# Record staging and hyperedge-weight fill moved from the vector engine to GpSimd, and the order of the scalar engine's last set-up steps

A Trainium2 kernel in raw Bass, reviewed for correctness before it was run.

## The reference

~~~python
import numpy as np
import jax
import jax.numpy as jnp
def _softmax(x, axis=-1):
    return jax.nn.softmax(x, axis=axis)
def _gelu(x):
    return jax.nn.gelu(x, approximate=True)
def _silu(x):
    return jax.nn.silu(x)
def _sigmoid(x):
    return jax.nn.sigmoid(x)
def _layernorm(x, axis=-1, eps=1e-05):
    m = jnp.mean(x, axis=axis, keepdims=True)
    v = jnp.var(x, axis=axis, keepdims=True)
    return (x - m) / jnp.sqrt(v + eps)
def _scatter_add(tgt, idx, src, axis=0):
    return tgt.at[idx].add(src)
def _segment_sum(src, seg, n):
    return jax.ops.segment_sum(src, seg, n)
kernel_name = 'mk_gnn_preln_d4_gnn_r64_33214a'
def setup_inputs(seed: int=0):
    np.random.seed(seed)
    _w = jnp.asarray
    def _rec_inputs():
        import jax
        import jax.numpy as jnp
        _gk = jax.random.key(seed)
        x = -0.0003713 + 1 * jax.random.normal(jax.random.fold_in(_gk, 1), (100000, 128), jnp.float32)
        src = jax.random.randint(jax.random.fold_in(_gk, 2), (25000,), 0, 100000, jnp.int32)
        dst = jnp.minimum((100000 * jax.random.uniform(jax.random.fold_in(_gk, 3), (25000,)) ** 2.0).astype(jnp.int32), 99999)
        _o = jnp.argsort(dst, stable=True)
        src = src[_o]
        dst = dst[_o]
        edge_attr_4 = -0.00166765 + 0.999426 * jax.random.normal(jax.random.fold_in(_gk, 12), (25000, 4), jnp.float32)
        edge_attr_8 = -0.00016606 + 0.999594 * jax.random.normal(jax.random.fold_in(_gk, 13), (25000, 8), jnp.float32)
        edge_type_8 = jax.random.randint(jax.random.fold_in(_gk, 15), (25000,), 0, 8, jnp.int32)
        edge_weight = jax.random.uniform(jax.random.fold_in(_gk, 16), (25000,), jnp.float32, 0.0, 1)
        node_vec1 = 0.00192408 + 1.00201 * jax.random.normal(jax.random.fold_in(_gk, 17), (100000, 1), jnp.float32)
        node_vec1_n2 = 0.00192408 + 1.00201 * jax.random.normal(jax.random.fold_in(_gk, 18), (100000, 1), jnp.float32)
        return (x, src, dst, edge_attr_4, edge_attr_8, edge_type_8, edge_weight, node_vec1, node_vec1_n2)
    x, src, dst, edge_attr_4, edge_attr_8, edge_type_8, edge_weight, node_vec1, node_vec1_n2 = _rec_inputs()
    def _L0_gnn_setup():
        import jax, jax.numpy as jnp
        import numpy as np
        N_NODES = 100000
        N_EDGES = 50000
        D_IN = 128
        D_OUT = 128
        key = jax.random.key(seed)
        k1, k2, k3, k4, k5, k6 = jax.random.split(key, 6)
        inputs = jax.random.normal(k1, (N_NODES, D_IN), dtype=jnp.float32)
        edge_row = jax.random.randint(k2, (N_EDGES,), 0, N_NODES, dtype=jnp.int32)
        edge_col = jax.random.randint(k3, (N_EDGES,), 0, N_NODES, dtype=jnp.int32)
        edge_weight = jax.random.uniform(k4, (N_EDGES,), dtype=jnp.float32)
        limit = float(np.sqrt(6.0 / (D_IN + D_OUT)))
        weight = jax.random.uniform(k5, (D_IN, D_OUT), minval=-limit, maxval=limit, dtype=jnp.float32)
        bias = jnp.zeros((D_OUT,), dtype=jnp.float32)
        return {'inputs': inputs, 'edge_row': edge_row, 'edge_col': edge_col, 'edge_weight': edge_weight, 'weight': weight, 'bias': bias}
    _L0_gnn_all = _L0_gnn_setup()
    _L0_gnn_in = {k: v for k, v in _L0_gnn_all.items() if k in ('weight', 'bias')}
    del _L0_gnn_all
    def _L1_gnn_setup():
        import jax, jax.numpy as jnp
        import numpy as np
        N = 100000
        E = 25000
        D = 128
        H = 4
        C = D // H
        def leaky(x, slope):
            return jnp.where(x >= 0, x, slope * x)
        key = jax.random.key(seed)
        ks = jax.random.split(key, 12)
        s = 1.0 / np.sqrt(D)
        return {'x': jax.random.normal(ks[0], (N, D), jnp.float32), 'edge_index': jax.random.randint(ks[1], (2, E), 0, N, jnp.int32), 'edge_type': jax.random.randint(ks[2], (E,), 0, 8, jnp.int32), 'W1': jax.random.normal(ks[3], (D, D), jnp.float32) * s, 'b1': jnp.zeros((D,), jnp.float32), 'Wg': jax.random.normal(ks[4], (D, D), jnp.float32) * s, 'att_src': jax.random.normal(ks[5], (1, H, C), jnp.float32) * s, 'att_dst': jax.random.normal(ks[6], (1, H, C), jnp.float32) * s, 'bias_g': jnp.zeros((D,), jnp.float32), 'W2': jax.random.normal(ks[7], (D, D), jnp.float32) * s, 'b2': jnp.zeros((D,), jnp.float32)}
    _L1_gnn_all = _L1_gnn_setup()
    _L1_gnn_in = {k: v for k, v in _L1_gnn_all.items() if k in ('W1', 'b1', 'Wg', 'att_src', 'att_dst', 'bias_g', 'W2', 'b2')}
    del _L1_gnn_all
    def _L2_gnn_setup():
        import jax, jax.numpy as jnp
        import numpy as np
        from jax.ops import segment_sum
        N = 100000
        M = 20000
        E = 25000
        D_IN = 128
        D_OUT = 128
        key = jax.random.key(seed)
        k1, k2, k3, k4, k5, k6 = jax.random.split(key, 6)
        x = jax.random.normal(k1, (N, D_IN), dtype=jnp.float32)
        node_idx = jax.random.randint(k2, (E,), 0, N)
        he_idx = jax.random.randint(k3, (E,), 0, M)
        hyperedge_index = jnp.stack([node_idx, he_idx], axis=0)
        hyperedge_weight = jax.random.uniform(k4, (M,), dtype=jnp.float32)
        W = jax.random.normal(k5, (D_OUT, D_IN), dtype=jnp.float32) / np.sqrt(D_IN)
        b = jax.random.normal(k6, (D_OUT,), dtype=jnp.float32) * 0.01
        return {'x': x, 'hyperedge_index': hyperedge_index, 'hyperedge_weight': hyperedge_weight, 'W': W, 'b': b}
    _L2_gnn_all = _L2_gnn_setup()
    _L2_gnn_in = {k: v for k, v in _L2_gnn_all.items() if k in ('hyperedge_weight', 'W', 'b')}
    del _L2_gnn_all
    def _L3_gnn_setup():
        import jax, jax.numpy as jnp
        import numpy as np
        N = 25000
        E = 6250
        MUL = 32
        NSC = 8
        HID = 64
        WNUM = 4 * MUL
        NUM_NEIGH = 16.0
        INV_SQRT3 = 1.0 / np.sqrt(3.0)
        key = jax.random.key(seed)
        ks = jax.random.split(key, 13)
        return {'node_input': jax.random.normal(ks[0], (N, 4 * MUL), jnp.float32), 'node_attr_input': jax.random.normal(ks[1], (N, 1), jnp.float32), 'node_attr_output': jax.random.normal(ks[2], (N, 1), jnp.float32), 'edge_src': jax.random.randint(ks[3], (E,), 0, N), 'edge_dst': jax.random.randint(ks[4], (E,), 0, N), 'edge_attr': jax.random.normal(ks[5], (E, 4), jnp.float32), 'edge_scalar_attr': jax.random.normal(ks[6], (E, NSC), jnp.float32), 'w1_s': jax.random.normal(ks[7], (MUL, MUL), jnp.float32), 'w1_v': jax.random.normal(ks[8], (MUL, MUL), jnp.float32), 'Wfc1': jax.random.normal(ks[9], (NSC, HID), jnp.float32), 'Wfc2': jax.random.normal(ks[10], (HID, WNUM), jnp.float32), 'w2_s': jax.random.normal(ks[11], (2, MUL, MUL), jnp.float32), 'w2_v': jax.random.normal(ks[12], (2, MUL, MUL), jnp.float32)}
    _L3_gnn_all = _L3_gnn_setup()
    _L3_gnn_in = {k: v for k, v in _L3_gnn_all.items() if k in ('w1_s', 'w1_v', 'Wfc1', 'Wfc2', 'w2_s', 'w2_v')}
    del _L3_gnn_all
    return {'x': x, 'src': src, 'dst': dst, 'edge_attr_4': edge_attr_4, 'edge_attr_8': edge_attr_8, 'edge_type_8': edge_type_8, 'edge_weight': edge_weight, 'node_vec1': node_vec1, 'node_vec1_n2': node_vec1_n2, 'L0_gnn_weight': _L0_gnn_in['weight'], 'L0_gnn_bias': _L0_gnn_in['bias'], 'L1_gnn_W1': _L1_gnn_in['W1'], 'L1_gnn_b1': _L1_gnn_in['b1'], 'L1_gnn_Wg': _L1_gnn_in['Wg'], 'L1_gnn_att_src': _L1_gnn_in['att_src'], 'L1_gnn_att_dst': _L1_gnn_in['att_dst'], 'L1_gnn_bias_g': _L1_gnn_in['bias_g'], 'L1_gnn_W2': _L1_gnn_in['W2'], 'L1_gnn_b2': _L1_gnn_in['b2'], 'L2_gnn_hyperedge_weight': _L2_gnn_in['hyperedge_weight'], 'L2_gnn_W': _L2_gnn_in['W'], 'L2_gnn_b': _L2_gnn_in['b'], 'L3_gnn_w1_s': _L3_gnn_in['w1_s'], 'L3_gnn_w1_v': _L3_gnn_in['w1_v'], 'L3_gnn_Wfc1': _L3_gnn_in['Wfc1'], 'L3_gnn_Wfc2': _L3_gnn_in['Wfc2'], 'L3_gnn_w2_s': _L3_gnn_in['w2_s'], 'L3_gnn_w2_v': _L3_gnn_in['w2_v']}
def reference(x, src, dst, edge_attr_4, edge_attr_8, edge_type_8, edge_weight, node_vec1, node_vec1_n2, L0_gnn_weight, L0_gnn_bias, L1_gnn_W1, L1_gnn_b1, L1_gnn_Wg, L1_gnn_att_src, L1_gnn_att_dst, L1_gnn_bias_g, L1_gnn_W2, L1_gnn_b2, L2_gnn_hyperedge_weight, L2_gnn_W, L2_gnn_b, L3_gnn_w1_s, L3_gnn_w1_v, L3_gnn_Wfc1, L3_gnn_Wfc2, L3_gnn_w2_s, L3_gnn_w2_v):
    import jax
    import jax.numpy as jnp
    def _L0_gnn_ref(inputs, edge_row, edge_col, edge_weight, weight, bias):
        import jax, jax.numpy as jnp
        import numpy as np
        N_NODES = 100000
        N_EDGES = 50000
        D_IN = 128
        D_OUT = 128
        support = inputs @ weight
        messages = edge_weight[:, None] * support[edge_col]
        out = jax.ops.segment_sum(messages, edge_row, num_segments=N_NODES)
        return out + bias
    def _L1_gnn_ref(x, edge_index, edge_type, W1, b1, Wg, att_src, att_dst, bias_g, W2, b2):
        import jax, jax.numpy as jnp
        import numpy as np
        N = 100000
        E = 25000
        D = 128
        H = 4
        C = D // H
        def leaky(x, slope):
            return jnp.where(x >= 0, x, slope * x)
        x = leaky(x, 0.01) @ W1.T + b1
        h = (x @ Wg.T).reshape(N, H, C)
        a_src = jnp.sum(h * att_src, axis=-1)
        a_dst = jnp.sum(h * att_dst, axis=-1)
        src, dst = (edge_index[0], edge_index[1])
        alpha = leaky(a_src[src] + a_dst[dst], 0.2)
        amax = jax.ops.segment_max(alpha, dst, num_segments=N)
        amax = jnp.where(jnp.isfinite(amax), amax, 0.0)
        ex = jnp.exp(alpha - amax[dst])
        denom = jax.ops.segment_sum(ex, dst, num_segments=N)
        coeff = ex / (denom[dst] + 1e-16)
        msg = h[src] * coeff[:, :, None]
        out = jax.ops.segment_sum(msg, dst, num_segments=N)
        out = out.reshape(N, H * C) + bias_g
        out = leaky(out, 0.01) @ W2.T + b2
        return out
    def _L2_gnn_ref(x, hyperedge_index, hyperedge_weight, W, b):
        import jax, jax.numpy as jnp
        import numpy as np
        from jax.ops import segment_sum
        N = 100000
        M = 20000
        E = 25000
        D_IN = 128
        D_OUT = 128
        node_idx = hyperedge_index[0]
        he_idx = hyperedge_index[1]
        num_nodes = x.shape[0]
        num_he = hyperedge_weight.shape[0]
        d_e = segment_sum(jnp.ones_like(he_idx, dtype=x.dtype), he_idx, num_segments=num_he)
        d_e = jnp.clip(d_e, 1.0, None)
        d_v = segment_sum(hyperedge_weight[he_idx], node_idx, num_segments=num_nodes)
        d_v = jnp.clip(d_v, 1.0, None)
        d_v_inv_sqrt = d_v ** (-0.5)
        x_prime = x * d_v_inv_sqrt[:, None]
        he_feat = segment_sum(x_prime[node_idx], he_idx, num_segments=num_he)
        he_feat = he_feat * (hyperedge_weight / d_e)[:, None]
        out = segment_sum(he_feat[he_idx], node_idx, num_segments=num_nodes)
        out = out * d_v_inv_sqrt[:, None]
        return out @ W.T + b
    def _L3_gnn_ref(node_input, node_attr_input, node_attr_output, edge_src, edge_dst, edge_attr, edge_scalar_attr, w1_s, w1_v, Wfc1, Wfc2, w2_s, w2_v):
        import jax, jax.numpy as jnp
        import numpy as np
        N = 25000
        E = 6250
        MUL = 32
        NSC = 8
        HID = 64
        WNUM = 4 * MUL
        NUM_NEIGH = 16.0
        INV_SQRT3 = 1.0 / np.sqrt(3.0)
        n = node_input.shape[0]
        xs = node_input[:, :MUL]
        xv = node_input[:, MUL:].reshape(n, MUL, 3)
        a = node_attr_input[:, 0]
        inv1 = 1.0 / np.sqrt(MUL * 1.0)
        xs1 = jnp.einsum('nu,n,uw->nw', xs, a, w1_s) * inv1
        xv1 = jnp.einsum('nui,n,uw->nwi', xv, a, w1_v) * inv1
        h = jax.nn.silu(edge_scalar_attr @ Wfc1 * (1.0 / np.sqrt(NSC)))
        w = (h @ Wfc2 * (1.0 / np.sqrt(HID))).reshape(-1, 4, MUL)
        es = xs1[edge_src]
        ev = xv1[edge_src]
        ys = edge_attr[:, 0]
        yv = edge_attr[:, 1:4]
        m0 = w[:, 0] * es * ys[:, None]
        m3 = w[:, 3] * jnp.einsum('eui,ei->eu', ev, yv) * INV_SQRT3
        m1 = w[:, 1][:, :, None] * es[:, :, None] * yv[:, None, :]
        m2 = w[:, 2][:, :, None] * ev * ys[:, None, None]
        ne = m0.shape[0]
        edge_features = jnp.concatenate([m0, m3, m1.reshape(ne, 3 * MUL), m2.reshape(ne, 3 * MUL)], axis=1)
        mid = jax.ops.segment_sum(edge_features, edge_dst, num_segments=n)
        mid = mid / np.sqrt(NUM_NEIGH)
        b = node_attr_output[:, 0]
        inv2 = 1.0 / np.sqrt(2.0 * MUL)
        s0 = mid[:, :MUL]
        s1 = mid[:, MUL:2 * MUL]
        v1 = mid[:, 2 * MUL:2 * MUL + 3 * MUL].reshape(n, MUL, 3)
        v2 = mid[:, 2 * MUL + 3 * MUL:].reshape(n, MUL, 3)
        out_s = (jnp.einsum('nu,n,uw->nw', s0, b, w2_s[0]) + jnp.einsum('nu,n,uw->nw', s1, b, w2_s[1])) * inv2
        out_v = (jnp.einsum('nui,n,uw->nwi', v1, b, w2_v[0]) + jnp.einsum('nui,n,uw->nwi', v2, b, w2_v[1])) * inv2
        return jnp.concatenate([out_s, out_v.reshape(n, 3 * MUL)], axis=1)
    edge_index = jnp.stack([src, dst])
    h = jnp.maximum(_layernorm(x, axis=-1), 0.0)
    x = x + _L0_gnn_ref(h, src, dst, edge_weight, L0_gnn_weight, L0_gnn_bias)
    h = jnp.maximum(_layernorm(x, axis=-1), 0.0)
    x = x + _L1_gnn_ref(h, edge_index, edge_type_8, L1_gnn_W1, L1_gnn_b1, L1_gnn_Wg, L1_gnn_att_src, L1_gnn_att_dst, L1_gnn_bias_g, L1_gnn_W2, L1_gnn_b2)
    h = jnp.maximum(_layernorm(x, axis=-1), 0.0)
    x = x + _L2_gnn_ref(h, edge_index, L2_gnn_hyperedge_weight, L2_gnn_W, L2_gnn_b)
    h = jnp.maximum(_layernorm(x, axis=-1), 0.0)
    x = x + _L3_gnn_ref(h, node_vec1, node_vec1_n2, src, dst, edge_attr_4, edge_attr_8, L3_gnn_w1_s, L3_gnn_w1_v, L3_gnn_Wfc1, L3_gnn_Wfc2, L3_gnn_w2_s, L3_gnn_w2_v)
    return x
_drawn_inputs = setup_inputs
def setup_inputs(seed=0):
    import zlib
    import numpy as np
    out = dict(_drawn_inputs(seed))
    spreads = {'L0_gnn_bias': (0.0, 0.1),
     'L1_gnn_b1': (0.0, 0.282),
     'L1_gnn_bias_g': (0.0, 0.1),
     'L1_gnn_b2': (0.0, 0.1)}
    factors = {'L1_gnn_att_src': 7.991, 'L1_gnn_att_dst': 8.0, 'L2_gnn_b': 5.152}
    for name, (base, spread) in spreads.items():
        noise = np.random.default_rng([zlib.crc32(name.encode()), seed]).standard_normal(out[name].shape)
        drawn = base * np.exp(spread * noise) if base else spread * noise
        out[name] = jnp.asarray(drawn.astype(out[name].dtype))
    for name, factor in factors.items():
        out[name] = (out[name] * factor).astype(out[name].dtype)
    return out
~~~

## The kernel before

This version passed the check below.

Parts that the change does not touch are left out, as marked.

~~~python
import math
from contextlib import ExitStack
import concourse.bass as bass
from concourse import mybir
N, E, D = 100000, 25000, 128
M = 20000
H, C = 4, 32
MUL, NSC, HID = 32, 8, 64
P = 128
TILES = math.ceil(E / P)
EP = TILES * P
F = 256
LANES = EP // F
GROUP = 4
NG = TILES // GROUP
GE = GROUP * P
UNROLL = 4
ROW = 132
COL_A, COL_B, COL_HW, COL_DV = 128, 129, 130, 131
SPARE = UNROLL * GROUP * P
TABLE = N + 1 + SPARE
REC = 16
R_SRC, R_DST, R_W, R_LAST, R_A4, R_A8 = 0, 1, 2, 3, 4, 8
LOG = 15
MID = N // 2
WEIGHTS_AT = 3
RUNS_AT = 12
LEAST = 256
BIG_NUM = 1.0e30
EPS = 1e-5
PER_LANE = N // P
CHUNK = 11
NCHUNK = PER_LANE // CHUNK
LEFT = N - PER_LANE * P
DBUF = 5
POOL_STEPS = 5
STEPS = NCHUNK // DBUF
AHEAD = 3
SIGN = -2147483648
# ... lines 40 to 103 left out
def build_gnn(nc, x, src, dst, edge_attr_4, edge_attr_8, edge_weight, node_vec1, node_vec1_n2,
              L0_W, L0_b, W1, b1, Wg, att_src, att_dst, bias_g, W2, b2, hw, L2_W, L2_b,
              w1_s, w1_v, Wfc1, Wfc2, w2_s, w2_v, table):
    ALU = mybir.AluOpType
    ACT = mybir.ActivationFunctionType
    AX = mybir.AxisListType
    rec_raw = nc.dram_tensor("rec_raw", (EP, REC), fp32).ap()
    rec_d = nc.dram_tensor("rec_d", (EP, REC), fp32).ap()
    keys_dram = {k: nc.dram_tensor(f"keys_{k}", (EP + 2,), fp32).ap() for k in ("dst", "src")}
    flags_dram = {k: nc.dram_tensor(f"flags_{k}", (EP,), fp32).ap() for k in ("dst", "clip", "src")}
    he_dram = nc.dram_tensor("he", (EP, D), fp32).ap()
    w_dram = nc.dram_tensor("edge_w", (P, TILES * 2 * D), fp32).ap()
    ctx = ExitStack()
    with ctx:
        def sb(name, shape, dt=fp32):
            return ctx.enter_context(nc.sbuf_tensor(name, shape, dt))
        def sem(name):
            return ctx.enter_context(nc.semaphore(name))
        bank = [ctx.enter_context(nc.psum_tensor(f"bank{k}", [P, 512], fp32)) for k in range(8)]
        big = sb("big", [P, TILES * ROW])
        work = sb("work", [P, 14000])
        rec = sb("rec", [P, TILES * REC])
        rec_s = sb("rec_s", [P, TILES * 4])
        sc_s = sb("sc_s", [P, TILES * 4])
# ... lines 128 to 156 left out
        wv_st = sb("wv_st", [P, 3 * 32])
        rec_st = big[:, 0:4096]
        src_i, dst_i = big[:, 4096:4352].bitcast(i32), big[:, 4352:4608].bitcast(i32)
        wt_in, at4_in, at8_in = big[:, 4608:4864], big[:, 4864:5888], big[:, 5888:7936]
        lane_bufs = [big[:, 8192 + k * F:8192 + (k + 1) * F] for k in range(8)]
        sort_b, sort_a = lane_bufs[0:2], lane_bufs[2:4]
# ... lines 163 to 166 left out
        DB = 10496
        dense = [big[:, DB + k * CHUNK * ROW:DB + (k + 1) * CHUNK * ROW].rearrange("p (r c) -> p r c", c=ROW)
                 for k in range(DBUF)]
        NV = DB + DBUF * CHUNK * ROW
        nv1, nv2, nvh = (big[:, NV + k * PER_LANE:NV + (k + 1) * PER_LANE] for k in range(3))
        LB = NV + 3 * PER_LANE
        left_rows = big[0:LEFT, LB:LB + ROW]
        zeros = big[:, LB + ROW:LB + ROW + SPARE // P * ROW]
        assert LB + (SPARE // P + 1) * ROW <= TILES * ROW
        hw_last = wv_st[:, 95:96]
        worst = wv_st[:, 94:95]
        SC = 2400
# ... lines 179 to 181 left out
        clipl, clprev, clnext = wk[12:15]
        same = {"dst": wk[15], "clip": wk[16], "src": wk[17]}
        SC += 18 * F
        ends, endz, carry = (work[0:LANES, SC + 4 * k:SC + 4 * k + 4] for k in range(3))
# ... lines 186 to 191 left out
        asked, answered = sem("pe_asked"), sem("pe_answered")
        pads_ready, raw_in, rec_ready, raw_stored = sem("pads_ready"), sem("raw_in"), sem("rec_ready"), sem("raw_stored")
        dvec_in, dense_ready = sem("dense_vectors_in"), sem("dense_consts")
        dense_in = [sem(f"dense_in{k}") for k in range(DBUF)]
        dense_out = [sem(f"dense_out{k}") for k in range(DBUF)]
# ... lines 197 to 205 left out
        flag_ready = sem("flag_ready")
        ids_in = sem("ids_in")
        roots = sem("roots_ready")
        def stage_end(eng, n):
# ... lines 210 to 224 left out
        R = loop_sems("rec", "taken")
        GCN = loop_sems("gcn", "var dev norm h diag turned chained delta kept")
        GAT = loop_sems("gat", "var dev taken norm h hT hTs hh kept logits")
        GATSUM = loop_sems("gatsum", "h turned chained biased z delta kept")
        HYP = loop_sems("hyp", "var dev taken norm h turned chained he hes")
        HYPSUM = loop_sems("hypsum", "turned chained delta kept at atT atTs fc fcs w ws wide")
        TP = loop_sems("tp", "var dev norm h hT hTs e feat turned chained delta kept")
# ... lines 232 to 269 left out
        def wide(ap, n=128):
            return ap.unsqueeze(2).broadcast_to([ap.shape[0], ap.shape[1], n])
        def over(ap, n):
            return ap.unsqueeze(1).broadcast_to([ap.shape[0], n, ap.shape[1]])
        def cols4(tile, G, width=4):
            return tile[:, bass.ds(G.g * width, width)] if not isinstance(G.g, int) else tile[:, G.g * width:(G.g + 1) * width]
# ... lines 276 to 278 left out
        SMALL_LOADS = [
# ... lines 280 to 289 left out
        def dense_chunk(eng, seq, i, q):
# ... lines 291 to 293 left out
            eng.tensor_copy(d_[:, :, COL_B], rows_at(nv2, i, q))
            eng.tensor_copy(d_[:, :, COL_HW], rows_at(nvh, i, q))
            eng.tensor_tensor(d_[:, :, 0:D], d_[:, :, 0:D], over(wts["C"][:, :], CHUNK), ALU.add).then_inc(dense_sum[q], 1)
        def rows_of(dram, G):
# ... lines 298 to 306 left out
        def _(sp):
            sp.wait_ge(consts_ready, 1)
            lane_rows = x[0:P * PER_LANE, :].rearrange("(p r) c -> p r c", r=PER_LANE)
            lane_out = table[0:P * PER_LANE, :].rearrange("(p r) c -> p r c", r=PER_LANE)
            sp.dma_start(nv1, node_vec1[0:P * PER_LANE, 0].rearrange("(p r) -> p r", r=PER_LANE)).then_inc(dvec_in, 16)
            sp.dma_start(nv2, node_vec1_n2[0:P * PER_LANE, 0].rearrange("(p r) -> p r", r=PER_LANE)).then_inc(dvec_in, 16)
            sp.dma_start(hw_last, hw[M - 1:M].partition_broadcast(P)).then_inc(dvec_in, 16)
            for to, of in SMALL_LOADS:
                sp.dma_start(to, of).then_inc(weights_in, 16)
# ... lines 316 to 332 left out
            assert n == N_WEIGHTS
            full, rest = M // PER_LANE, M % PER_LANE
            sp.wait_ge(dense_ready, 1)
            sp.dma_start(nvh[0:full, :], hw[0:full * PER_LANE].rearrange("(p r) -> p r", r=PER_LANE)).then_inc(dvec_in, 16)
            sp.dma_start(nvh[full:full + 1, 0:rest], hw[full * PER_LANE:M].unsqueeze(0)).then_inc(dvec_in, 16)
            def load_chunk(i, q):
                if not isinstance(i, int) or i > 0:
# ... lines 340 to 359 left out
            store_chunk(STEPS, 0)
            sp.dma_start(left_rows[:, 0:D], x[P * PER_LANE:N, :]).then_inc(left_in, 16)
            sp.dma_start(left_rows[:, COL_A:COL_A + 1], node_vec1[P * PER_LANE:N, :]).then_inc(left_in, 16)
            sp.dma_start(left_rows[:, COL_B:COL_B + 1], node_vec1_n2[P * PER_LANE:N, :]).then_inc(left_in, 16)
            sp.wait_ge(left_sum, 1)
            sp.dma_start(table[P * PER_LANE:N, :], left_rows).then_inc(left_out, 16)
            sp.dma_start(table[N:N + 1, :], zeros[0:1, 0:ROW]).then_inc(left_out, 16)
            sp.dma_start(table[N + 1:TABLE, :].rearrange("(p r) c -> p (r c)", p=P), zeros[:, 0:SPARE // P * ROW]
# ... lines 368 to 371 left out
            stage_end(sp, 1)
            for_groups(sp, lambda G: load_flags(sp, G, "src", GCN))
            stage_end(sp, 2)
            stage_end(sp, 3)
# ... lines 376 to 393 left out
            def body(G):
                load_flags(sp, G, "src", HYPSUM)
                if G.from_(2):
                    store(G.before(2))
# ... lines 398 to 401 left out
            stage_end(sp, 7)
            for_groups(sp, lambda G: load_flags(sp, G, "dst", TP))
            stage_end(sp, 8)
        @block.gpsimd
        def _(pool):
            g_ = nc.gpsimd
            for b in ("B1", "B2a", "B2b"):
                g_.memset(wts[b][:, :], 0.0)
            g_.memset(att[:, :], 0.0)
            g_.memset(wv_st[:, :], 0.0)
            g_.memset(ident[:, :], 0.0).then_inc(consts_ready, 1)
            g_.iota(pos[:, :], pattern=[[1, F]], base=0, channel_multiplier=F)
            g_.memset(one[:, :], 1.0)
            g_.memset(zero_col[:, :], 0.0)
            g_.memset(eps_col[:, :], EPS)
            g_.memset(edge_mark[:, :], -1.0)
            pool.wait_ge(consts_ready, 1)
            g_.affine_select(out=ident[:, :], in_=ident[:, :], compare_op=ALU.not_equal, fill=1.0, base=0,
                             pattern=[[-1, P]], channel_multiplier=1).then_inc(consts_ready, 1)
            def gathers(name, table_ap, of, free=None, columns=ROW, ring_=rows_r, done_before=0):
                def body(G):
                    if G.from_(UNROLL):
                        if free is None:
                            rows_in.wait(pool, name, G.before(UNROLL))
                        else:
                            pool.wait_ge(free, G.g + (done_before - UNROLL + 1))
                    for j, f in enumerate(of):
                        for t in range(GROUP):
                            k, at_ = j * GROUP + t, G.g * GROUP + t
                            to = (big[:, at_ * ROW:(at_ + 1) * ROW] if free is None
                                  else ring_[G.place][:, k * columns:(k + 1) * columns])
                            g_.indirect_dma_start(to, None, table_ap,
                                                  bass.IndirectOffsetOnAxis(ap=f[:, at_:at_ + 1], axis=0)
                                                  ).then_inc(of_rows(name).of(G), 16)
                return body
            def adds(name, of, ready, ring_=None):
                def body(G):
                    pool.wait_ge(ready, G.g + 1)
                    if G.from_(UNROLL):
                        added.wait(pool, name, G.before(UNROLL))
                    for k in range(GROUP):
                        at_ = G.g * GROUP + k
                        row = big[:, at_ * ROW:(at_ + 1) * ROW] if ring_ is None else ring_[G.place][:, k * ROW:(k + 1) * ROW]
                        g_.indirect_dma_start(table[:, :], bass.IndirectOffsetOnAxis(ap=of[:, at_:at_ + 1], axis=0),
                                              row, None, compute_op=ALU.add).then_inc(added.of(G), 16)
                return body
            def every_group(body):
                for g in range(NG):
                    body(group(g))
            pool.wait_ge(raw_stored, 16)
            unsorted = load_unsorted(pool)
            with pool.If(unsorted > 0):
                pool.wait_ge(e_ready, 1)
                every_group(gathers("BY_DST", rec_raw, [idx["e_d"]], R["taken"], REC))
            for k in range(DBUF):
                g_.memset(dense[k][:, :, COL_DV], 0.0)
            pool.wait_ge(biases_ready, 1)
            pool.wait_ge(dvec_in, 80)
            with pool.Fori(0, POOL_STEPS) as i:
                for q in range(DBUF):
                    dense_chunk(g_, pool, i, q)
            pool.wait_ge(recs_stored, 16)
            pool.wait_ge(e_ready, 2)
            every_group(gathers("BY_SRC", rec_d, [idx["e_s"]], R["taken"], REC, done_before=NG))
            stage_end(pool, 1)
            every_group(gathers("GCN", table, [idx["dst_s"]]))
            rows_in.wait_all(pool, "GCN")
            every_group(adds("GCN", idx["add_s"], GCN["kept"]))
            added.wait_all(pool, "GCN")
            stage_end(pool, 2)
            every_group(gathers("GAT", table, [idx["src_d"], idx["dst_d"]], GAT["taken"], ring_=rows8_r))
            stage_end(pool, 3)
            stage_end(pool, 4)
            every_group(adds("GATSUM", idx["add_d"], GATSUM["kept"], dl4_r))
            added.wait_all(pool, "GATSUM")
            stage_end(pool, 5)
            every_group(gathers("HYP", table, [idx["src_d"]], HYP["taken"]))
            stage_end(pool, 6)
            take = gathers("HYPSUM", he_dram, [idx["last_s"]], HYPSUM["turned"], D)
            add = adds("HYPSUM", idx["add_s"], HYPSUM["kept"], dl4h_r)
            def body(G):
                take(G)
                if G.from_(3):
                    add(G.before(3))
            every_group(body)
            for g in (NG - 3, NG - 2, NG - 1):
                add(group(g))
            added.wait_all(pool, "HYPSUM")
            stage_end(pool, 7)
            every_group(gathers("TP", table, [idx["src_d"]]))
            rows_in.wait_all(pool, "TP")
            every_group(adds("TP", idx["add_d"], TP["kept"]))
            added.wait_all(pool, "TP")
            stage_end(pool, 8)
        @block.tensor
        def _(pe):
            T = nc.tensor
            count = [0]
            def asked_next():
# ... lines 501 to 534 left out
            with pe.If(unsorted > 0):
                sort_transposes()
                asked_next()
                for b in range(2):
                    last = T.transpose(bank[0][0:LANES, b * P:(b + 1) * P],
                                       rec[:, :].rearrange("p (t c) -> p t c", c=REC)[:, b::2, R_SRC], ident[:, :])
                last.then_inc(answered, 1)
            with pe.If(unsorted < 1):
# ... lines 543 to 771 left out
        def _(act):
            S_ = nc.scalar
            act.wait_ge(pads_ready, 1)
            full, rest = E // F, E % F
            for to, of in ((src_i, src), (dst_i, dst)):
                act.dma_start(to[0:full, :], of[0:full * F].rearrange("(q f) -> q f", f=F)).then_inc(ids_in, 16)
                act.dma_start(to[full:full + 1, 0:rest], of[full * F:E].unsqueeze(0)).then_inc(ids_in, 16)
            full, rest = (E - 1) // F, (E - 1) % F
            act.dma_start(next_i[0:full, :], dst[1:full * F + 1].rearrange("(q f) -> q f", f=F)).then_inc(ids_in, 16)
            act.dma_start(next_i[full:full + 1, 0:rest], dst[full * F + 1:E].unsqueeze(0)).then_inc(ids_in, 16)
            full, rest = E // F, E % F
            act.wait_ge(pads_ready, 2)
            act.dma_start(wt_in[0:full, :], edge_weight[0:full * F].rearrange("(q f) -> q f", f=F)).then_inc(raw_in, 16)
            act.dma_start(wt_in[full:full + 1, 0:rest], edge_weight[full * F:E].unsqueeze(0)).then_inc(raw_in, 16)
            for to, of, c in ((at4_in, edge_attr_4, 4), (at8_in, edge_attr_8, 8)):
                act.dma_start(to[0:full, :], of[0:full * F, :].rearrange("(q f) c -> q (f c)", f=F)).then_inc(raw_in, 16)
                act.dma_start(to[full:full + 1, 0:rest * c], of[full * F:E, :].rearrange("(q f) c -> q (f c)", q=1)
                              ).then_inc(raw_in, 16)
            act.wait_ge(rec_ready, 1)
            act.dma_start(rec_raw.rearrange("(q f) c -> q (f c)", f=F), rec_st[0:LANES, :]).then_inc(raw_stored, 16)
            act.wait_ge(raw_stored, 16)
            def keep_records(name, to, n):
                def body(G):
                    of_rows(name).wait(act, name, G)
                    S_.copy(cols4(to, G, 4 * n).rearrange("p (t c) -> p t c", c=n),
                           rows_r[G.place][:, 0:4 * REC].rearrange("p (t c) -> p t c", c=REC)[:, :, 0:n]
                           ).then_inc(R["taken"], 1)
                for_groups(act, body)
            unsorted = load_unsorted(act)
            with act.If(unsorted > 0):
                keep_records("BY_DST", rec, REC)
            with act.If(unsorted < 1):
                act.dma_start(rec[:, :].rearrange("p (t c) -> p t c", c=REC),
                              rec_raw.rearrange("(t p) c -> p t c", p=P)).then_inc(raw_stored, 16)
                act.wait_ge(raw_stored, 32)
                act.sem_inc(R["taken"], NG)
            def exchange_keys(which, n_keys, n_done):
                act.wait_ge(keys_ready, n_keys)
                k = keys_dram[which]
                act.dma_start(k[1:EP + 1].rearrange("(q f) -> q f", f=F), keyl).then_inc(keys_stored, 16)
                act.dma_start(k[0:1].unsqueeze(0), edge_mark[0:1, 0:1]).then_inc(keys_stored, 16)
                act.dma_start(k[EP + 1:EP + 2].unsqueeze(0), edge_mark[0:1, 1:2]).then_inc(keys_stored, 16)
                act.wait_ge(keys_stored, 48 * n_done)
            def neighbours(which, n):
                k = keys_dram[which]
                act.dma_start(prevl, k[0:EP].rearrange("(q f) -> q f", f=F)).then_inc(keys_in, 16)
                act.dma_start(nextl, k[2:EP + 2].rearrange("(q f) -> q f", f=F)).then_inc(keys_in, 16)
                act.wait_ge(keys_in, 32 * n)
            def store_flags(which, n):
                act.wait_ge(flags_ready, n)
                act.dma_start(flags_dram[which].rearrange("(q f) -> q f", f=F), same[which]).then_inc(flags_stored, 16)
            exchange_keys("dst", 1, 1)
            neighbours("dst", 1)
            store_flags("dst", 1)
            store_flags("clip", 2)
            act.wait_ge(recs_ready, 1)
            act.dma_start(rec_d.rearrange("(t p) c -> p t c", p=P), rec[:, :].rearrange("p (t c) -> p t c", c=REC)
                          ).then_inc(recs_stored, 16)
            act.wait_ge(recs_stored, 16)
            exchange_keys("src", 3, 2)
            neighbours("src", 2)
            store_flags("src", 3)
            keep_records("BY_SRC", rec_s, 4)
            act.wait_ge(R["taken"], 2 * NG)
            act.wait_ge(flags_stored, 48)
            stage_end(act, 1)
            def deviations(G, S, tiles):
                act.wait_ge(S["var"], G.g + 1)
                s = small[G.slot]
                S_.activation(s[:, 104:104 + tiles], s[:, 81:81 + 2 * tiles:2], ACT.Sqrt, bias=eps_col[:, :]
                             ).then_inc(S["dev"], 1)
            def norm(G, S, v, h, tiles, stat):
                act.wait_ge(S["norm"], G.g + 1)
                for t in range(tiles):
                    last = S_.activation(h[:, t * P:(t + 1) * P], v(t), ACT.Relu, bias=stat[:, 8 + t:9 + t],
                                        scale=stat[:, t:t + 1])
                last.then_inc(S["h"], 1)
            def keep(G):
                act.wait_ge(GCN["delta"], G.g + 1)
                to = cols4(big, G, GROUP * ROW).rearrange("p (t c) -> p t c", c=ROW)
                S_.copy(to[:, :, 0:D], t4(bank[4 + G.slot][:, :]))
                S_.copy(to[:, :, COL_DV], bank[6 + G.slot][:, 0:GROUP]).then_inc(GCN["kept"], 1)
            def weigh(G):
                w4 = cols4(rec_s, G, 16)
                for t in range(GROUP):
                    c = slice(t * P, (t + 1) * P)
                    last = S_.mul(diag_r[G.slot][:, c], ident[:, :], w4[:, 4 * t + R_W:4 * t + R_W + 1])
                last.then_inc(GCN["diag"], 1)
            def body(G):
                deviations(G, GCN, GROUP)
                if G.from_(2):
                    act.wait_ge(GCN["turned"], G.g - 1)
                weigh(G)
                norm(G, GCN, lambda t: v_r[G.slot][:, t * P:(t + 1) * P], h_r[G.slot], GROUP, small[G.slot])
                if G.from_(2):
                    keep(G.before(2))
            for_groups(act, body)
            keep(group(NG - 2))
            keep(group(NG - 1))
            act.wait_ge(roots, 1)
            S_.activation(dvis_s[:, :], dvis_s[:, :], ACT.Sqrt).then_inc(roots, 1)
            stage_end(act, 2)
            def keep(G):
                act.wait_ge(GAT["hh"], G.g + 1)
                S_.copy(cols4(big, G, 512), bank[4 + G.slot][:, :]).then_inc(GAT["kept"], 1)
            def body(G):
                deviations(G, GAT, W8)
                if G.from_(2):
                    act.wait_ge(GAT["hT"], G.g - 1)
                norm(G, GAT, lambda t: v8[G.slot][:, t * P:(t + 1) * P], h8[G.slot], W8, small[G.slot])
                if G.from_(2):
                    keep(G.before(2))
                act.wait_ge(GAT["hT"], G.g + 1)
                for k in range(2):
# ... lines 886 to 951 left out
            def attrs(G):
                if G.from_(2):
                    act.wait_ge(HYPSUM["atT"], G.g - 1)
                S_.copy(small[G.slot][:, 0:GROUP * NSC].rearrange("p (t c) -> p t c", c=NSC),
                       cols4(rec, G, GROUP * REC).rearrange("p (t c) -> p t c", c=REC)[:, :, R_A8:R_A8 + NSC]
                       ).then_inc(HYPSUM["at"], 1)
            def body(G):
# ... lines 959 to 978 left out
                act.wait_ge(TP["delta"], G.g + 1)
                b4 = cols4(sc_d, G, 16)
                to = cols4(big, G, GROUP * ROW)
                for t in range(GROUP):
                    last = S_.mul(to[:, t * ROW:t * ROW + D], bank[7][:, t * P:(t + 1) * P], b4[:, 4 * t + 1:4 * t + 2])
                last.then_inc(TP["kept"], 1)
            def body(G):
                deviations(G, TP, GROUP)
                if G.from_(2):
                    act.wait_ge(TP["hT"], G.g - 1)
                norm(G, TP, lambda t: cols4(big, G, GROUP * ROW)[:, t * ROW:t * ROW + D], h_r[G.slot], GROUP, small[G.slot])
                if G.from_(2):
                    act.wait_ge(TP["feat"], G.g - 1)
                act.dma_start(w_r[G.slot], at(w_dram, G, 1024)).then_inc(w_in.of(G), 16)
                act.wait_ge(TP["hT"], G.g + 1)
                if G.from_(1):
                    act.wait_ge(TP["e"], G.g)
                S_.copy(hT_s, bank[0][:, :]).then_inc(TP["hTs"], 1)
                if G.from_(3):
                    keep(G.before(3))
            for_groups(act, body)
            keep(group(NG - 3))
            keep(group(NG - 2))
            keep(group(NG - 1))
            act.wait_ge(TP["kept"], NG)
            stage_end(act, 8)
        @block.vector
        def _(dve):
            V = nc.vector
            order = Order(dve, vec)
            link, done, need = order.link, order.done, order.need
            count = [0]
            def ask(ins):
                count[0] += 1
                ins.then_inc(asked, 1)
                dve.wait_ge(answered, count[0])
            V.memset(src_i, N)
            V.memset(dst_i, N)
            V.memset(next_i, N).then_inc(pads_ready, 1)
            V.memset(wt_in, 0.0)
            V.memset(at4_in, 0.0)
            V.memset(at8_in, 0.0)
            V.memset(zeros, 0.0).then_inc(pads_ready, 1)
            dve.wait_ge(ids_in, 16 * 6)
            dve.wait_ge(consts_ready, 2)
            link(V.tensor_copy(key_f, dst_i))
            link(V.tensor_tensor(tmp_f, key_f, next_i, ALU.is_gt))
            ask(V.tensor_reduce(worst, tmp_f, AX.X, ALU.max))
            V.tensor_reduce(steps_down[:, :], bank[1][0:1, 0:P], AX.X, ALU.max).then_inc(flag_ready, 1)
            dve.wait_ge(dvec_in, 48)
            V.tensor_copy(nvh, hw_last.broadcast_to([P, PER_LANE])).then_inc(dense_ready, 1)
            dve.wait_ge(raw_in, 16 * 6)
            r16 = rec_st.rearrange("p (f c) -> p f c", c=REC)
            link(V.tensor_copy(r16[:, :, R_SRC], src_i))
            link(V.tensor_copy(r16[:, :, R_DST], dst_i))
            link(V.tensor_copy(r16[:, :, R_W], wt_in))
            link(V.memset(r16[:, :, R_LAST], 0.0))
            link(V.tensor_copy(r16[:, :, R_A4:R_A4 + 4], at4_in.rearrange("p (f c) -> p f c", c=4)))
            V.tensor_copy(r16[:, :, R_A8:R_A8 + 8], at8_in.rearrange("p (f c) -> p f c", c=8)).then_inc(rec_ready, 1)
            link(V.tensor_scalar(gray, pos[:, :], 1, None, ALU.logical_shift_right))
            link(V.tensor_tensor(gray, gray, pos[:, :], ALU.bitwise_xor))
            def to_int(ap):
                return ap.bitcast(i32)
            def turn_signs(k):
                of, by = (pos[:, :], 30) if k == 0 else (gray, 31 - k)
                link(V.tensor_scalar(flip, of, by, SIGN, ALU.logical_shift_left, ALU.bitwise_and))
                link(V.tensor_tensor(to_int(sort_b[0]), to_int(sort_b[0]), flip, ALU.bitwise_xor))
            def step(bufs, b, dist, ask_pe=False):
                x_ = bufs[b].rearrange("p (n two d) -> p n two d", two=2, d=dist)
                y_ = bufs[1 - b].rearrange("p (n two d) -> p n two d", two=2, d=dist)
                done(V.tensor_tensor(y_[:, :, 0, :], x_[:, :, 0, :], x_[:, :, 1, :], ALU.min))
                ins = V.tensor_tensor(y_[:, :, 1, :], x_[:, :, 0, :], x_[:, :, 1, :], ALU.max)
                if ask_pe:
                    ask(ins)
                else:
                    link(ins)
            def sort(kf, between=lambda k: None):
                m_i = to_int(tmp_g)
                link(V.tensor_scalar(tmp_f, kf, float(-MID), None, ALU.add))
                link(V.scalar_tensor_tensor(tmp_f, tmp_f, -1.0, tmp_f, ALU.mult, ALU.max))
                link(V.tensor_scalar(m_i, tmp_f, float(LEAST), None, ALU.add))
                link(V.scalar_tensor_tensor(to_int(sort_b[0]), m_i, LOG, pos[:, :], ALU.logical_shift_left, ALU.bitwise_or))
                link(V.tensor_scalar(m_i, kf, float(MID), None, ALU.is_lt))
                link(V.scalar_tensor_tensor(to_int(sort_b[0]), m_i, 31, to_int(sort_b[0]), ALU.logical_shift_left, ALU.bitwise_or))
                turn_signs(0)
                for k in range(1, LOG + 1):
                    b = 0
                    if k <= 8:
                        dists = [1 << j for j in range(k - 1, -1, -1)]
                        for d_ in dists:
                            step(sort_b, b, d_)
                            b = 1 - b
                        if b:
                            link(V.tensor_copy(sort_b[0], sort_b[1]))
                    else:
                        for_ask = V.tensor_copy(sort_a[1][:, 0:1], sort_b[0][:, 0:1])
                        ask(for_ask)
                        link(V.tensor_copy(sort_a[0].rearrange("p (q b) -> p b q", b=2),
                                           bank[0][:, 0:F].rearrange("p (b q) -> p b q", b=2)))
                        a = 0
                        for j in range(k - 1, 7, -1):
                            step(sort_a, a, (1 << j) // P, ask_pe=(j == 8))
                            a = 1 - a
                        link(V.tensor_copy(sort_b[0], bank[0][:, 0:F]))
                        for j in range(7, -1, -1):
                            step(sort_b, b, 1 << j)
                            b = 1 - b
                    if k < LOG:
# ... lines 1087 to 1115 left out
            def carries(n, ends_of, z_of, op1, op0, initial, forward):
                link(V.tensor_copy(ends[:, 0:n], ends_of))
                ask(V.tensor_copy(endz[:, 0:n], z_of.broadcast_to([LANES, n])))
                done(V.memset(run[0:n, :], initial))
                link(V.tensor_copy(rows[0:n, 0:2 * LANES], bank[1][0:n, 0:2 * LANES]))
# ... lines 1121 to 1153 left out
            def dense_rest():
                dve.wait_ge(dvec_in, 80)
                with dve.Fori(POOL_STEPS, STEPS) as i:
                    for q in range(DBUF):
                        dense_chunk(V, dve, i, q)
                dense_chunk(V, dve, STEPS, 0)
                dve.wait_ge(left_in, 48)
                done(V.tensor_copy(left_rows[:, COL_HW:COL_HW + 1], hw_last[0:LEFT, :]))
                done(V.memset(left_rows[:, COL_DV:COL_DV + 1], 0.0))
                done(V.tensor_copy(zeros[0:1, COL_HW:COL_HW + 1], hw_last[0:1, :]))
                V.tensor_tensor(left_rows[:, 0:D], left_rows[:, 0:D], wts["C"][0:LEFT, :], ALU.add).then_inc(left_sum, 1)
            unsorted = load_unsorted(dve)
# ... lines 1166 to 1173 left out
            with dve.If(unsorted < 1):
                link_, order.off = order.off, start
                V.tensor_copy(keyl, key_f[0:LANES, :]).then_inc(keys_ready, 1)
                dve.wait_ge(keys_ready, 1)
                done(V.tensor_copy(key_f, src_i))
                dve.sem_inc(e_ready, 1)
                dve.sem_inc(asked, count[0] - start_asked)
                dve.sem_inc(vec, link_ - order.off)
                order.off = link_
            to_cols(V.tensor_copy(fb, keyl), key_col["dst"][:, :])
            rec3 = rec[:, :].rearrange("p (t c) -> p t c", c=REC)
            def prepare_weights():
                dve.wait_ge(weights_in, 16 * N_WEIGHTS)
                bg, lbg = cols[:, 1:2], cols[:, 2:3]
                link(V.scalar_tensor_tensor(lbg, bg, 0.01, bg, ALU.mult, ALU.max))
                link(V.tensor_copy(wts["K3"][:, :], cols[:, 0:1].broadcast_to([P, P])))
                ask(V.tensor_copy(wts["lbgB"][:, :], lbg.broadcast_to([P, P])))
                link(V.tensor_copy(attw[:, :], bank[1][:, 0:8]))
                for b, w in enumerate(("WgT", "W2T", "L2T")):
# ... lines 1193 to 1215 left out
            def meanwhile(k):
# ... lines 1217 to 1234 left out
                ask(V.tensor_copy(fa, fb))
                V.tensor_copy(rec3[:, :, R_LAST].rearrange("p (q b) -> p b q", b=2),
                              bank[0][:, 0:TILES].rearrange("p (b q) -> p b q", b=2)).then_inc(recs_ready, 1)
                dve.wait_ge(recs_ready, 1)
                link(V.tensor_scalar(fb, keyl, float(M), None, ALU.is_lt))
                run_sums(fb, fa, 1)
                to_cols(V.tensor_copy(clnext, fa), cnt_col[:, :])
                link(V.tensor_copy(idx["src_d"][:, :], rec3[:, :, R_SRC]))
                link(V.tensor_copy(idx["dst_d"][:, :], rec3[:, :, R_DST]))
            sort(key_f, meanwhile)
            dve.wait_ge(keys_stored, 48)
            unpack(idx["e_s"], 3)
            dense_rest()
            dve.wait_ge(keys_in, 64)
            run_flags(keyl, prevl, nextl, "src")
            targets(idx["add_s"])
            dve.wait_ge(R["taken"], 2 * NG)
            rs = rec_s[:, :].rearrange("p (t c) -> p t c", c=4)
            link(V.tensor_copy(idx["dst_s"][:, :], rs[:, :, R_DST]))
            link(V.tensor_copy(idx["last_s"][:, :], rs[:, :, R_LAST]))
            stage_end(dve, 1)
            def variances(G, S, tiles):
# ... lines 1257 to 1289 left out
            def front(G):
# ... lines 1291 to 1296 left out
                need(order.off)
                done(V.tensor_copy(r[:, :, D:COL_DV], wide(zero_col[:, :].broadcast_to([P, GROUP]), 3)))
                statistics(G, GCN, lambda t: v_r[G.slot][:, t * P:(t + 1) * P], GROUP)
            def chains(G):
# ... lines 1301 to 1411 left out
            link(V.tensor_tensor(hsc_col[:, :], hsc_col[:, :], d4[:, :, 2], ALU.mult))
            link(V.tensor_tensor(rec3[:, :, R_A4:R_A4 + 4], rec3[:, :, R_A4:R_A4 + 4], wide(s4[:, :, 0], 4), ALU.mult))
            stage_end(dve, 5)
            def front(G):
# ... lines 1416 to 1440 left out
            def widen(G):
# ... lines 1442 to 1445 left out
                to = wide_r[G.slot].rearrange("p (t k c) -> p t k c", t=GROUP, c=MUL)
                y = cols4(rec, G, GROUP * REC).rearrange("p (t c) -> p t c", c=REC)
                def times(k_to, n, w_, y_):
                    return V.tensor_tensor(to[:, :, k_to:k_to + n, :], w_.broadcast_to([P, GROUP, n, MUL]),
                                           y[:, :, R_A4 + y_:R_A4 + y_ + n].unsqueeze(3).broadcast_to([P, GROUP, n, MUL]),
                                           ALU.mult)
                done(times(0, 1, w[:, :, 0:1, :], 0))
# ... lines 1453 to 1466 left out
            def features(G):
# ... lines 1468 to 1475 left out
                at_ = order.off
                done(V.tensor_tensor(f[:, :, 5:8, :], ev, w[:, :, 4:5, :].broadcast_to([P, GROUP, 3, MUL]), ALU.mult))
                need(at_)
                done(V.tensor_reduce(f[:, :, 4, :], tv.rearrange("p t i c -> p t c i"), AX.X, ALU.add))
                V.tensor_tensor(f[:, :, 0:4, :], e_[:, :, 0:32].unsqueeze(2).broadcast_to([P, GROUP, 4, MUL]),
                                w[:, :, 0:4, :], ALU.mult).then_inc(TP["feat"], 1)
            def chain2(G):
# ... lines 1483 to 1495 left out
N_WEIGHTS = 12 + 2 * H + 1 + 3 + 2 * 4
_INS = ["x", "src", "dst", "edge_attr_4", "edge_attr_8", "edge_weight", "node_vec1", "node_vec1_n2",
# ... lines 1498 to 1501 left out
def kernel(**inputs):
# ... lines 1503 to 1508 left out
    for name in _INS:
        a = _np.ascontiguousarray(inputs[name])
        arrays[f"in_{name}_dram"] = a
        args.append(nc.dram_tensor(f"in_{name}_dram", a.shape, _mybir.dt.from_np(a.dtype), kind="ExternalInput").ap())
    args.append(nc.dram_tensor("out_0_dram", (TABLE, ROW), _mybir.dt.float32, kind="ExternalOutput").ap())
# ... lines 1514 to 1517 left out
~~~

## The change

The set-up phase is bound by the vector engine, which must sort the edge keys. The change hands the building of the 16-word edge records and the fill of `nvh` to GpSimd, which is idle at that point, so the sort can start earlier. On the scalar engine the store of the source flags moves behind `keep_records("BY_SRC", ...)`. Collecting the gathered records can then overlap the vector engine's part of the dense pass instead of waiting for its last flags.

~~~diff
--- before.py
+++ after.py
@@ -447,8 +447,19 @@
                 return body
             def every_group(body):
                 for g in range(NG):
                     body(group(g))
+            pool.wait_ge(dvec_in, 48)
+            g_.tensor_copy(nvh, hw_last.broadcast_to([P, PER_LANE])).then_inc(dense_ready, 1)
+            pool.wait_ge(ids_in, 16 * 6)
+            pool.wait_ge(raw_in, 16 * 6)
+            r16 = rec_st.rearrange("p (f c) -> p f c", c=REC)
+            g_.tensor_copy(r16[:, :, R_SRC], src_i)
+            g_.tensor_copy(r16[:, :, R_DST], dst_i)
+            g_.tensor_copy(r16[:, :, R_W], wt_in)
+            g_.memset(r16[:, :, R_LAST], 0.0)
+            g_.tensor_copy(r16[:, :, R_A4:R_A4 + 4], at4_in.rearrange("p (f c) -> p f c", c=4))
+            g_.tensor_copy(r16[:, :, R_A8:R_A8 + 8], at8_in.rearrange("p (f c) -> p f c", c=8)).then_inc(rec_ready, 1)
             pool.wait_ge(raw_stored, 16)
             unsorted = load_unsorted(pool)
             with pool.If(unsorted > 0):
                 pool.wait_ge(e_ready, 1)
@@ -829,11 +840,11 @@
                           ).then_inc(recs_stored, 16)
             act.wait_ge(recs_stored, 16)
             exchange_keys("src", 3, 2)
             neighbours("src", 2)
-            store_flags("src", 3)
             keep_records("BY_SRC", rec_s, 4)
             act.wait_ge(R["taken"], 2 * NG)
+            store_flags("src", 3)
             act.wait_ge(flags_stored, 48)
             stage_end(act, 1)
             def deviations(G, S, tiles):
                 act.wait_ge(S["var"], G.g + 1)
@@ -1024,18 +1035,8 @@
             link(V.tensor_copy(key_f, dst_i))
             link(V.tensor_tensor(tmp_f, key_f, next_i, ALU.is_gt))
             ask(V.tensor_reduce(worst, tmp_f, AX.X, ALU.max))
             V.tensor_reduce(steps_down[:, :], bank[1][0:1, 0:P], AX.X, ALU.max).then_inc(flag_ready, 1)
-            dve.wait_ge(dvec_in, 48)
-            V.tensor_copy(nvh, hw_last.broadcast_to([P, PER_LANE])).then_inc(dense_ready, 1)
-            dve.wait_ge(raw_in, 16 * 6)
-            r16 = rec_st.rearrange("p (f c) -> p f c", c=REC)
-            link(V.tensor_copy(r16[:, :, R_SRC], src_i))
-            link(V.tensor_copy(r16[:, :, R_DST], dst_i))
-            link(V.tensor_copy(r16[:, :, R_W], wt_in))
-            link(V.memset(r16[:, :, R_LAST], 0.0))
-            link(V.tensor_copy(r16[:, :, R_A4:R_A4 + 4], at4_in.rearrange("p (f c) -> p f c", c=4)))
-            V.tensor_copy(r16[:, :, R_A8:R_A8 + 8], at8_in.rearrange("p (f c) -> p f c", c=8)).then_inc(rec_ready, 1)
             link(V.tensor_scalar(gray, pos[:, :], 1, None, ALU.logical_shift_right))
             link(V.tensor_tensor(gray, gray, pos[:, :], ALU.bitwise_xor))
             def to_int(ap):
                 return ap.bitcast(i32)
~~~

## The check

The check is the build for the chip, then a run in the instruction-level simulator with its race detector on. The run must end, and the outputs must be finite and agree with the reference within bounds. The ways it can end:

A. it passes
B. a data race: two accesses to the same memory (SBUF, PSUM or DRAM) that nothing orders, a PSUM bank conflict among them
C. a semaphore race: a wait that different increments can meet, or an increment or clear that is not ordered with a wait and can change what the wait sees
D. deadlock or hang: instructions wait on each other for ever, whether the build finds the cycle, the simulator stops, or the run times out
E. NaN or inf turns up in an output or on the way
F. wrong values: finite, but they differ from the reference by more than the check allows
G. a read of memory that was never written or still holds another tile's data, or an access out of bounds
H. the build refuses the kernel: no space, an operand or instruction that the hardware rules do not allow, or a check of the builder such as low-precision accumulation
I. the chip stops the program with an error

## The review, before the run

**Staging inputs, now read by GpSimd.** `src_i`, `dst_i`, `wt_in`, `at4_in` and `at8_in` are padded by vector memsets, then partly overwritten by scalar-queue DMAs.
- The pad rows have no DMA of their own, so GpSimd needs a path back to the memsets.
- That path exists: memset, `pads_ready`, `act.wait_ge(pads_ready, 1)` or `2`, the DMA, then `ids_in` or `raw_in`.
- GpSimd waits for `16 * 6` on both. `ids_in` gets 2 × 2 + 2 = 6 DMAs and `raw_in` gets 2 + 2 × 2 = 6, so each wait means every transfer has landed.

**`rec_st`.** The vector version linked each write but the last; the new one has no wait between the six GpSimd instructions.
- They write columns 0, 1, 2, 3, 4–7 and 8–15, which are disjoint and cover all 16 words. None reads another's output.
- Only the last raises `rec_ready`. The version that passed relies on the same in-order completion: several `g_.memset` calls before one `consts_ready` increment, and `dense_chunk` before `dense_sum`.
- Per the Trainium skill's GPSIMD Engine Reference, the hazard between GpSimd instructions is reading partitions that another core wrote. That does not occur here.
- The scalar engine's `rec_ready` wait still precedes the DMA to `rec_raw`.

**`nvh` and `hw_last`.** GpSimd waits for `dvec_in` 48, the three DMAs issued before `dense_ready`.
- The two DMAs that raise it to 80 are issued only after GpSimd's own `dense_ready`, so they cannot help satisfy 48.
- The vector engine lost its wait for 48, but `dense_rest` opens with `dve.wait_ge(dvec_in, 80)` before it reads `nvh` or `hw_last`.
- The rows of `nvh` that no DMA touches are ordered through `dense_ready`, SP and those last DMAs.
- `worst` is column 94 and `hw_last` column 95 of `wv_st`, so those writes are disjoint. All weight loads already preceded SP's `dense_ready` wait, so the new signaller removes no visible protection for them.

**Overlap in `big`.** `rec_st` is 0–4095 and the inputs end at 7936. Sort lanes start at 8192 and dense buffers at 10496. The vector engine may now sort while records are built without touching the same columns. Later gathers into `big` come after stage 1.

**Deadlock.** GpSimd waits on SP and scalar DMAs, which need `consts_ready` 1 and `pads_ready` 2. Both are raised before the new block or by unconditional vector memsets. The `raw_stored` wait follows GpSimd's own `rec_ready`. `consts_ready` 2 is also raised earlier, so the first PE request is not held up.

**Moved `store_flags`.**
- The vector engine reaches `run_flags(..., "src")` after `keys_in` 64, which `neighbours("src", 2)` supplies earlier on the scalar engine. It waits for `R["taken"]` at `2 * NG` only afterwards, so there is no cycle.
- `BY_SRC` gathers need `recs_stored` and `e_ready` 2, neither of which depends on the third flag store.
- `flags_stored` still reaches 3 × 16 = 48 before `stage_end(act, 1)`, so SP's later flag load stays ordered.
- The gather ring has four places. GpSimd could already fill all four without the scalar engine, so earlier draining touches no new addresses.
- `rec_s` is now written before `flags_ready` 3. It is a separate tensor, and its visible vector read waits for `2 * NG`.

**Counts, instructions and numerics.** The removed links shift `order.off` uniformly before the branch, where compensation uses differences. GpSimd already runs `tensor_copy`, strided memset and broadcast operands. Indices up to 100000 are exact in fp32. No GpSimd operand is in PSUM. The next PE write to `bank[1]` follows a later `ask`, after the `steps_down` read.

**Least trusted place.** The early writes to `rec_s` and the early vector sort depend on elided lines having no alias, such as a scratch view of `rec_s` or a sort lane over an input. The visible layout leaves room for separate buffers, and nothing shown suggests an alias.

Chances: A 87%, B 6%, C 1%, D 2%, E 0.5%, F 1.5%, G 0.5%, H 1%, I 0.5%.

Forecast: A

## The result

The version passed the check. It also gave the right result on a Trainium2 chip.

## Which parts matter

Each of these was run through the same check:

- the change without its part at lines 451 to 451 (from `pool.wait_ge(raw_stored, 16)`) of the kernel before: deadlocked ("DeadlockException: Deadlock detected! / simulate(): machine quiescent with 40 timeline(s) still parked — deadlock: /   core 0 I-10155: parked on SemWait { wait: SyncWait { sync_type: semaphore, id: 107, ant_name: Some("rec_ready"), wait_mode: sem_ge_imm, wait_value: Some(1), wait_reg: None }, receive_overhead_ns: 4 }")
- the change without its part at lines 833 to 836 (from `store_flags("src", 3)`) of the kernel before: passed the check
- the change without its part at lines 1028 to 1037 (from `dve.wait_ge(dvec_in, 48)`) of the kernel before: failed with a data race ("RaceCondition: Single-core race (core 0) / WRITE(big) without proper synchronization with prior op WRITE(big) which is Pool instruction #18, but this WRITE is only synchronized with Pool instructions through #17. / Prior Instruction I-636 :  PL TensorCopy wait:S[dense_vectors_in]>=48 out=[dt.float32@big_set+19318:[[25872, 128], [1, 781]]] in=[dt.float32@wv_st_set+95:[[96, 128], [0, 781]]]  update:S[dense_consts]++1")

## Why

**Exactly one producer for `rec_ready` and `dense_ready`.** The diff moves both increments from the vector engine to GpSimd, and the part runs show that the two halves belong together.
- Without the GpSimd block, no printed instruction raises `rec_ready`. The scalar engine reaches `act.wait_ge(rec_ready, 1)` before it issues the DMA that raises `raw_stored`, and GpSimd's next step is `pool.wait_ge(raw_stored, 16)`. The run deadlocked, and the tool names a wait on `rec_ready` for 1.
- With the vector block left in as well, both engines fill `nvh`. That run failed with a race on `big`. The prior write is the Pool TensorCopy at `big_set+19318`.
- The number identifies the buffer. `NV` is 10496 + 5·11·132 = 17756, and `nvh` starts two vectors of 781 later, at 19318. The source `wv_st_set+95` is `hw_last`.
- The report does not print the second write. The vector engine's own copy fits. Either engine's increment would then also meet `sp.wait_ge(dense_ready, 1)`.

**Order of `nvh`.** SP issues three `dvec_in` DMAs (48), waits for `dense_ready`, then issues two more (80). GpSimd waits for 48, copies and raises `dense_ready`. Had it waited for 80, it would have waited on DMAs that SP issues only after that increment, which is a deadlock (not run). The vector engine reads `nvh` only after `dve.wait_ge(dvec_in, 80)` in `dense_rest`.

**Staging inputs.** The vector block inherited its wait on `ids_in` from earlier in its own stream. GpSimd has no such history, so the change adds `pool.wait_ge(ids_in, 16 * 6)` beside the one on `raw_in`. Six DMAs of 16 feed each semaphore. Without the `ids_in` wait the order of the `src_i` and `dst_i` reads after their DMAs would rest on the later `raw_in` DMAs alone: the Trainium skill's DMA: Bandwidth & Descriptors states that completion is not FIFO per issuing engine, so a later DMA says nothing about SDMA engines of an earlier one that it does not use (not run). The pad rows are ordered through `pads_ready` and the scalar engine's DMAs.

**Place of the block.** It stands before `pool.wait_ge(raw_stored, 16)`. After that line, GpSimd would wait for a store that itself waits for `rec_ready`, which GpSimd would not yet have raised (not run).

**Vector work that now starts earlier.** Records and inputs occupy columns 0–7935 of `big`, and the lane buffers start at 8192. The vector engine no longer pauses for `raw_in` before sorting, and no race was reported.

**Moved `store_flags`.** The version with the old order passed too, so passing the check depends on neither order. `flags_stored` reaches 48 before `stage_end(act, 1)` either way.

**Not settled.** The runs do not test the staging waits one by one, and they give no times, so the hoped-for overlap is unmeasured. Aliases in the elided lines are covered only by the passing run.

## On a chip

The version gave the right result on a Trainium2 chip, so the new GpSimd copies, with their strided and broadcast operands, worked in that run. One right result does not exclude a rare ordering fault there. The Trainium skill's GPSIMD Engine Reference warns that consecutive GpSimd instructions are no barrier between its cores, but by the code none of the six record writes reads what another of them wrote.

## The review in hindsight

The forecast was right. What decided it was following the two moved increments to GpSimd and the vector engine's lost `dvec_in` wait to a later one (its lost `raw_in` wait needs no successor, since no printed vector instruction still reads those inputs): `dvec_in` at 48 against the two DMAs that come after `dense_ready`, and `dve.wait_ge(dvec_in, 80)` standing in for the vector engine's lost wait. The part runs agree: removing the new producer deadlocked on `rec_ready`, and keeping both producers raced on `nvh`.

The review also judged that the move of `store_flags` closes no cycle and loses no ordering. The run with the old order passed as well, which fits. The place it trusted least was aliases in elided lines, and the passing run reported no race from one.

## What to carry to other kernels

When work moves to another engine, take the insertion and the deletion as one change: check that each increment it moved is raised by the new engine and no longer by the old one. Here the missing producer gave a deadlock and the doubled one a race. List the waits the old engine had already passed and give the new engine its own, since a later DMA's completion need not show that an earlier one has landed. Then check that the new place in the stream comes before any wait that depends on the moved work.
